# A change to a kernel

A Trainium2 kernel in raw Bass for eight cores. Each change is traced through the code before it is run; then its result is given, and at the end why.

## The inputs

From the reference program:

~~~python
kernel_name = 'mk_vit_tower_cls_d4_tok_img1024_r4_60f518'
~~~

The reference program's inputs, by name, type and shape, before any split over the cores:

~~~text
x: float32 [4, 5, 128, 128]
cls_tok: float32 [1, 1, 256]
L0_tok_W: float32 [320, 256]
L0_tok_gamma: float32 [256]
L0_attn_WQ: float32 [1024, 256]
L0_attn_bQ: float32 [1024]
L0_attn_WK: float32 [1024, 256]
L0_attn_bK: float32 [1024]
L0_attn_WV: float32 [1024, 256]
L0_attn_bV: float32 [1024]
L0_attn_WO: float32 [256, 1024]
L0_attn_bO: float32 [256]
L0_attn_Wg: float32 [1024, 256]
L0_attn_bg: float32 [1024]
L0_attn_alpha_logit: float32 [16, 64]
L0_attn_ln_gamma: float32 [256]
L0_attn_ln_beta: float32 [256]
L0_ffn_w1_shared: float32 [256, 1024]
L0_ffn_w2_shared: float32 [1024, 256]
L0_ffn_w1_routed: float32 [8, 256, 1024]
L0_ffn_w2_routed: float32 [8, 1024, 256]
L0_ffn_w_router: float32 [256, 8]
L1_attn_W_qkv: float32 [3072, 256]
L1_attn_b_qkv: float32 [3072]
L1_attn_W_o: float32 [256, 1024]
L1_attn_b_o: float32 [256]
L1_ffn_Wg: float32 [16, 256]
L1_ffn_W1: float32 [16, 256, 256]
L1_ffn_b1: float32 [16, 256]
L1_ffn_W2: float32 [16, 256, 256]
L1_ffn_b2: float32 [16, 256]
L1_ffn_W3: float32 [16, 256, 256]
L1_ffn_b3: float32 [16, 256]
L2_attn_Wq: float32 [256, 256]
L2_attn_Wk: float32 [256, 256]
L2_attn_Wv: float32 [256, 256]
L2_ffn_classifier_weight: float32 [40, 256]
L2_ffn_e_score_correction_bias: float32 [40]
L2_ffn_gate_up_proj: float32 [40, 256, 256]
L2_ffn_down_proj: float32 [32, 256, 128]
L3_attn_W_in: float32 [256, 1024]
L3_attn_W_delta: float32 [512, 512]
L3_attn_b_delta: float32 [512]
L3_attn_W_B: float32 [512, 16]
L3_attn_W_C: float32 [512, 16]
L3_attn_A_log: float32 [512, 16]
L3_attn_D_param: float32 [512]
L3_attn_W_out: float32 [512, 256]
L3_ffn_gate_w: float32 [8, 256]
L3_ffn_gate_b: float32 [8]
L3_ffn_w1: float32 [8, 1024, 256]
L3_ffn_b1: float32 [8, 1024]
L3_ffn_w2: float32 [8, 256, 1024]
L3_ffn_b2: float32 [8, 256]
~~~

## The kernel

This version passes the check below. Parts that the changes do not touch are left out, as marked.

~~~python
from contextlib import ExitStack
import numpy as np
import concourse.bass as bass
from concourse import mybir
P = 128
D = 256
C = D // P
CORES = 8
B = 4
N = 257
T = N + 1
OWN = 130
# ... lines 13 to 28 left out
DI, NS, KT = 512, 16, 4
# ... lines 30 to 71 left out
def build(nc, dram, out):
# ... lines 73 to 79 left out
    with ctx:
# ... lines 81 to 115 left out
        ps = ctx.enter_context(nc.psum_tensor("ps", [P, 8, BANK], f32))
# ... lines 117 to 135 left out
        def keep_clock(pe, n, x=mean_mat, bank=7):
            for _ in range(n):
                pe.matmul(ps[:, bank, 0:P], x, x, start=True, stop=True)
        class Norm:
# ... lines 140 to 150 left out
            def pe(self, pe):
# ... lines 152 to 156 left out
                keep_clock(pe, 2)
# ... lines 158 to 162 left out
                keep_clock(pe, 6)
# ... lines 164 to 226 left out
        def tok_pe(pe):
            pe.wait_ge(sem("tok_zero"), 1)
            keep_clock(pe, 19)
# ... lines 230 to 277 left out
        def a0_pe(pe):
            n0.pe(pe)
            pe.wait_ge(sem("const_in"), 16)
            keep_clock(pe, 3)
# ... lines 282 to 336 left out
            def mix(n):
                pe.wait_ge(sem("pair_vsb"), n + 1)
                if n == HP - 1:
                    keep_clock(pe, 10)
# ... lines 341 to 348 left out
            def output(n):
                if n == HP - 1:
                    keep_clock(pe, 4)
                pe.wait_ge(sem("pair_og"), n + 1)
                for d in range(C):
                    mm = pe.matmul(ps[:, 3 + 3 * d, 0:N], raw("a0", n)[:, 1024 + d * P:1024 + (d + 1) * P], og0, start=True, stop=True)
                mm.then_inc(sem("pair_y"), 1)
            project(0)
            keep_clock(pe, 5, bank=6)
            scores(0)
            project(1)
            for n in range(HP):
# ... lines 361 to 363 left out
                output(n)
# ... lines 365 to 523 left out
        class Layer:
# ... lines 525 to 544 left out
            def total(self, n):
                f, p = self.f, self.p
                every, plain, split = f.units * f.groups, not f.gated, f.split
                return {"xs": len(parts(f.width)) * split, "wuhi": every * split, "wu": every * split, "wdhi": f.units * f.dn_parts * split, "wd": f.units * f.dn_parts * split,
                        "hps": every, "sig": every, "raw": every * f.gated, "raws": f.units * f.gated,
                        "hi": (f.units if f.gated else every) * split, "hid": (f.units if f.gated else every) * split, "out": f.units, "taken": f.units * plain,
                        "added": f.units if plain else 1, "logits": 1, "cw": 1, "cwps": 1, "cwt": 1, "rows_out": 16,
                        **{f"rows{i}": 16 * (i < len(self.chunks)) for i in range(4)},
                        "shifted": p in ("f0", "f2"), "prob": p != "f3", "zero": 2 * (p == "f2")}[n]
            def at(self, n, v):
                return self.sem(n), sum(x.total(n) for x in Layer.all[:self.index]) + v
# ... lines 556 to 558 left out
            def done(self):
                return self.at("added", self.total("added"))
# ... lines 561 to 749 left out
        class Gated(Layer):
# ... lines 751 to 773 left out
            def pe(self, pe):
# ... lines 775 to 777 left out
                for s in self.steps_range():
                    o = s - f.lag - 2
                    for g in range(f.groups):
# ... lines 781 to 787 left out
                        if g == 0 and 0 <= o < f.units:
                            if s > f.units:
                                self.wait(pe, "raw", f.units * f.groups)
                                keep_clock(pe, 2, bank=0)
                            self.output(pe, o)
                keep_clock(pe, 4, bank=0)
            def output(self, pe, o):
                f, w = self.f, self.f.width
                self.wait(pe, "wd", o + 1)
                self.wait(pe, "hid", o + 1)
                if o == 0:
                    self.wait(pe, "cwt", 1)
                if self.p == "f1" and o == 0:
                    for d in range(C):
                        pe.matmul(ps[:, 4 + d, 0:w], vec("f1_b2")[0:16, d * P:(d + 1) * P], self.cwt, start=True, stop=False)
                fresh, final = o == 0 and self.p != "f1", o == f.units - 1
                for d in range(C):
                    for m in range(f.mt):
                        mm = split3(pe, ps[:, 4 + d, 0:w], [x[:, m * D + d * P:m * D + (d + 1) * P] for x in self.wd[o % len(self.wd)]],
                                    [x[:, m, :] for x in self.hid[o % 3]], fresh and m == 0, final and m == f.mt - 1)
                mm.then_inc(self.sem("out"), 1)
# ... lines 809 to 881 left out
        class Plain(Layer):
# ... lines 883 to 908 left out
            def pe(self, pe):
# ... lines 910 to 951 left out
                if f.split:
                    keep_clock(pe, 11, bank=0)
# ... lines 954 to 1054 left out
        def a1_pe(pe):
# ... lines 1056 to 1085 left out
            def mix(n):
                pe.wait_ge(sem("pair_added"), HP + 1 + n + 1)
                if n == HP - 1:
                    keep_clock(pe, 7)
# ... lines 1090 to 1095 left out
            def output(n):
                if n == HP - 1:
                    keep_clock(pe, 4)
                pe.wait_ge(sem("pair_og"), HP + n + 1)
                for d in range(C):
                    mm = pe.matmul(ps[:, 3 + 3 * d, 0:N], raw("a1", n)[:, 768 + d * P:768 + (d + 1) * P], og1, start=True, stop=True)
                mm.then_inc(sem("pair_y"), 1)
# ... lines 1103 to 1106 left out
            for n in range(HP):
# ... lines 1108 to 1110 left out
                output(n)
# ... lines 1112 to 1231 left out
        def a2_pe(pe):
# ... lines 1233 to 1263 left out
            def score(n, bank):
# ... lines 1265 to 1274 left out
                if n >= 2:
                    keep_clock(pe, 2, bank=bank)
# ... lines 1277 to 1343 left out
            keep_clock(pe, 4, bank=2)
            final(1)
            keep_clock(pe, 10, bank=2)
# ... lines 1347 to 1380 left out
            take(QUADS - 1)
            b = FINAL2[1]
            act.wait_ge(sem("a2_f"), 2)
            act.activation(rc2[1], ps[:, b + 1, 0:N], ACT.Ln).then_inc(sem("a2_ln"), 1)
            act.wait_ge(sem("a2_ln"), 1)
            act.activation(rc2[1], rc2[1], ACT.Exp, scale=-1.0).then_inc(sem("a2_inv"), 1)
        def a2_dve(dve):
            n2.dve(dve)
            def taken_values():
                dve.wait_ge(sem("a2_vps"), 1)
                dve.wait_ge(sem("a2_zero"), 4)
                for t in range(2):
                    dve.tensor_copy(vt2[:, t, :, 0:ONE], ps[:, 0, t * D:(t + 1) * D].rearrange("p (h x) -> p h x", x=16))
                own_head = ident[0:HEADS, 0:HEADS]
                dve.tensor_copy(vr2[:, :, ONE], own_head)
                dve.tensor_tensor(vr2[:, :, 0:ONE], ps[0:HEADS, 1, 0:D].rearrange("p (h x) -> p h x", x=16), spread(own_head, 16), ALU.mult).then_inc(sem("a2_vsb"), 1)
            def last_token(j):
                dve.wait_ge(sem("a2_qk"), j + 1)
                heads = const("block16")[:, j * HEADS:(j + 1) * HEADS]
                dve.tensor_scalar(qlx2[:, j], spread(heads[:, H4 * j:H4 * (j + 1)], 32), q2[j][:, N - 1:N], None, ALU.mult)
                dve.tensor_scalar(kl2[:, j], heads, k2[j][:, N - 1:N], None, ALU.mult).then_inc(sem("a2_ql"), 1)
            def maxima(n, bank):
                if n == LAST:
                    dve.wait_ge(sem("a2_sl"), 1)
                    dve.tensor_reduce(ml2, ps[:, bank:bank + QUADS, 0:N], AX.X, ALU.max, negate=True).then_inc(sem("a2_ml"), 1)
                    return
                dve.wait_ge(sem("a2_s"), n + 1)
                dve.tensor_reduce(nmx2[:, n // 2, n % 2, :, ONE], ps[:, bank:bank + H4, 0:N], AX.X, ALU.max, negate=True).then_inc(sem("a2_m"), 1)
            def lowered(j):
                dve.wait_ge(sem("a2_ql"), j + 1)
                dve.wait_ge(sem("a2_ml"), 1)
                dve.scalar_tensor_tensor(q2[j][:, N - 1:N], const("k_one"), ml2[:, j:j + 1], q2[j][:, N - 1:N], ALU.mult, ALU.add)
                dve.wait_ge(sem("a2_t"), j + 1)
                dve.tensor_tensor(q2[j][:, 0:N - 1], q2[j][:, 0:N - 1], ps[:, 4 + j, 0:N - 1], ALU.add).then_inc(sem("a2_qm"), 1)
            def add(c):
                b = FINAL2[c]
                dve.wait_ge(sem("a2_f"), c + 1)
                if c == 0:
                    dve.reciprocal(rc2[0], ps[:, b + 1, 0:N]).then_inc(sem("a2_rc"), 1)
                dve.wait_ge(sem(("a2_rc", "a2_inv")[c]), 1)
                dve.tensor_tensor(zo2[c], ps[:, b, 0:N], rc2[c], ALU.mult).then_inc(sem("a2_zo"), 1)
                dve.wait_ge(sem("a2_zo"), c + 1)
                dve.tensor_tensor(HT[:, c, 0:N], HT[:, c, 0:N], zo2[c], ALU.add).then_inc(sem("a2_taken"), 1)
            taken_values()
            last_token(0)
            for n, (which, bank) in enumerate(PHASE1):
                maxima(which, bank)
                if n < 3:
                    last_token(n + 1)
            for j in range(QUADS):
                lowered(j)
            for k in range(f2.f.ahead):
                f2.low_up(dve, k, 0)
            add(0)
            add(1)
        def a2_pool(pool):
            pool.wait_ge(*f1.done())
            pool.memset(vt2[:, :, :, ONE:32], 0.0).then_inc(sem("a2_zero"), 1)
            pool.wait_ge(sem("a2_zero"), 1)
            pool.memset(vt2[:, :, :, ONE], 1.0).then_inc(sem("a2_zero"), 1)
            pool.memset(vr2, 0.0).then_inc(sem("a2_zero"), 1)
            pool.memset(nmx2, 0.0).then_inc(sem("a2_zero"), 1)
        h_a2 = (sem("a2_taken"), 2)
        f2 = Gated(FFNS[2], HT, h_a2)
        XP = XN2
        n3 = Norm(HT, XP, f2.done())
        ar = Arena(a3_floor)
        SCAN = N - 1
        PAIRS = NS // 2
        STEPS = KT * PAIRS
        u3, r3, d3 = ar.take("u3", KT, N), ar.take("r3", KT, OWN), ar.take("d3", KT, N)
        ab3, du3 = ar.take("ab3", KT, N), ar.take("du3", KT, N)
        y3 = [ar.take(f"y3{i}", OWN) for i in range(KT)]
        a3c, a3e = ar.take("a3c", KT * NS), ar.take("a3e", KT * NS)
        b03, h03, bt3 = ar.take("b03", NS), ar.take("h03", KT, NS), ar.take("bt3", 2, NS)
        dg3 = ar.take("dg3", 2, NS, P)
        dt3 = [ar.take(f"dt3{i}", 2, P) for i in range(2)]
        ct3 = ar.take("ct3", OWN)
        c3 = ar.take("c3", NS, OWN)
        dA3 = [ar.take(f"dA3{i}", 2, SCAN) for i in range(6)]
# ... lines 1461 to 1467 stand in the diff
        win3 = raw("a3_in").rearrange("p (k m) -> p k m", m=2 * DI)
        wde3 = raw("a3_delta").rearrange("p (k m) -> p k m", m=DI)
        own = slice(PRE, N)
        kept = slice(PRE - 1, SCAN)
        def res_out(m):
            return ps[:, 4 + m, 0:OWN]
        def c_out(j):
            return ps[:, 3 - j % 2, 0:2 * OWN]
        def y_out(ct):
            return ps[:, 1 + ct % 2, 0:OWN]
        def z_out(d):
            return ps[:, 3 - 2 * d, 0:OWN]
        def state_in(q):
            return ps[:, state_bank[q % BC_AHEAD], :].rearrange("p (n t) -> p n t", t=SCAN)
        bt_out = [ps[:, 1, t * NS:(t + 1) * NS] for t in range(2)]
        b0_out, ct_out = ps[:, 1, 2 * NS:3 * NS], ps[0:NS, 2, 0:OWN]
        delta_out, dt_out = ps[:, 0, 0:N], ps[:, 0, 0:2 * P]
        def a3_pe(pe):
            n3.pe(pe)
            pe.wait_ge(*n3.done())
            loaded(pe, "a3_in")
            for m in range(KT):
                for k in range(C):
                    mm = pe.matmul(ps[:, m, 0:N], win3[:, k, m * P:(m + 1) * P], XP[:, k, 0:N], start=(k == 0), stop=(k == C - 1))
                mm.then_inc(sem("a3_ups"), 1)
            for m in range(KT):
                for k in range(C):
                    mm = pe.matmul(res_out(m), win3[:, k, DI + m * P:DI + (m + 1) * P], XP[:, k, own], start=(k == 0), stop=(k == C - 1))
                mm.then_inc(sem("a3_rps"), 1)
            def delta(m):
                if m:
                    pe.wait_ge(sem("a3_dt"), m)
                for k in range(KT):
                    if m == 0:
                        pe.wait_ge(sem("a3_u"), k + 1)
                    mm = pe.matmul(delta_out, wde3[:, k, m * P:(m + 1) * P], u3[:, k, :], start=(k == 0), stop=(k == KT - 1))
                mm.then_inc(sem("a3_deps"), 1)
            def columns_of_b():
                for t in range(2):
                    for k in range(KT):
                        pe.matmul(bt_out[t], u3[:, k, 1 + t * P:1 + (t + 1) * P], wbc3[:, k, 0:NS], start=(k == 0), stop=(k == KT - 1))
                keep_clock(pe, 2, bank=3)
                for k in range(KT):
                    mm = pe.matmul(b0_out, u3[:, k, 0:1].broadcast_to([P, P]), wbc3[:, k, 0:NS], start=(k == 0), stop=(k == KT - 1))
                mm.then_inc(sem("a3_btps"), 1)
            def rows_of_c():
                for k in range(KT):
                    mm = pe.matmul(ct_out, wbc3[:, k, NS:2 * NS], u3[:, k, own], start=(k == 0), stop=(k == KT - 1))
                mm.then_inc(sem("a3_ctps"), 1)
            def spread_c(j):
                pe.wait_ge(sem("a3_ct"), 1)
                if j >= 2:
                    pe.wait_ge(sem("a3_cact"), j - 1)
                for i in range(2):
                    n = 2 * j + i
                    mm = pe.matmul(c_out(j)[:, i * OWN:(i + 1) * OWN], ident[:, n:n + 1].broadcast_to([P, P]), ct3, start=True, stop=True)
                mm.then_inc(sem("a3_cps"), 1)
            def turn_du(ct):
                pe.wait_ge(sem("a3_du"), ct + 1)
                for t in range(2):
                    mm = pe.transpose(dt_out[:, t * P:(t + 1) * P], du3[:, ct, 1 + t * P:1 + (t + 1) * P], ident)
                mm.then_inc(sem("a3_dtps"), 1)
            def inputs(q):
                ct, j = q // PAIRS, q % PAIRS
                if j == 0:
                    pe.wait_ge(sem("a3_dt"), ct + 1)
                if ct == 0:
                    if j < DG_LOW:
                        pe.wait_ge(sem("a3_dg_low"), 2 * (j + 1))
                    else:
                        pe.wait_ge(sem("a3_dg_high"), 2 * (j - DG_LOW + 1))
                if q == 0:
                    pe.wait_ge(sem("a3_r"), KT)
                if q >= BC_AHEAD:
                    pe.wait_ge(sem("a3_scan"), q - BC_AHEAD + 1)
                for t in range(2):
                    mm = pe.matmul(state_in(q)[:, :, t * P:(t + 1) * P], dt3[ct % 2][:, t, :], dg3[:, t, 2 * j:2 * j + 2, :], start=True, stop=True)
                mm.then_inc(sem("a3_dbu"), 1)
            def total(q):
                ct, j = q // PAIRS, q % PAIRS
                if j == 0:
                    if ct >= 2:
                        pe.wait_ge(sem("a3_y"), ct - 1)
                    pe.wait_ge(sem("a3_dD"), KT)
                    pe.matmul(y_out(ct), dD3[:, ct, :], u3[:, ct, own], start=True, stop=False)
                final = q == STEPS - 1
                pe.wait_ge(*((sem("a3_hl"), 1) if final else (sem("a3_hc"), q + 1)))
                rows = 1 if j % 2 and not final else 2
                for i in range(rows):
                    mm = pe.matmul(y_out(ct), ident, hb3[q % HB][:, i, kept], start=False, stop=(j == PAIRS - 1 and i == rows - 1))
                mm.then_inc(sem("a3_tot"), 1)
            def output(ct, d):
                pe.wait_ge(sem("a3_y"), ct + 1)
                mm = pe.matmul(z_out(d), wo3[:, ct, d * P:(d + 1) * P], y3[ct], start=(ct == 0), stop=(ct == KT - 1))
                if ct == KT - 1:
                    mm.then_inc(sem("a3_o"), 1)
            loaded(pe, "a3_delta")
            delta(0)
            loaded(pe, "a3_bcout")
            columns_of_b()
            turn_du(0)
            keep_clock(pe, 3, bank=3)
            inputs(0)
            inputs(1)
            rows_of_c()
            for q in range(BC_AHEAD):
                if q >= 2:
                    inputs(q)
# ... lines 1576 to 1582 stand in the diff
                    turn_du(q // PAIRS + 1)
                if q in (PAIRS - 3, 2 * PAIRS - 3):
# ... lines 1585 to 1598 stand in the diff
            n3.act(act)
            act.wait_ge(sem("ln_log"), n3.n + 1)
            act.activation(rs3, SQ[:, 0, 0:OWN], ACT.Exp, scale=-0.5).then_inc(sem("a3_rs"), 1)
            act.activation(a3e, vec("A_log"), ACT.Exp).then_inc(sem("a3_ae"), 1)
            for m in range(KT):
                act.wait_ge(sem("a3_ups"), m + 1)
                act.activation(u3[:, m, :], ps[:, m, 0:N], ACT.Silu).then_inc(sem("a3_u"), 1)
            for m in range(KT):
                act.wait_ge(sem("a3_rps"), m + 1)
                act.activation(r3[:, m, :], res_out(m), ACT.Silu).then_inc(sem("a3_r"), 1)
            ready_table(act, ACT.Exp)
            def softplus(m):
                e, b = ab3[:, m, :], vec("b_delta")[:, m:m + 1]
                act.wait_ge(sem("a3_deps"), m + 1)
                act.activation(e, delta_out, ACT.Abs, bias=b).then_inc(sem("a3_abs"), 1)
                if m:
                    act.activation(d3[:, m, :], delta_out, ACT.Relu, bias=b).then_inc(sem("a3_pre"), 1)
                act.wait_ge(sem("a3_abs"), m + 1)
                act.activation(e, e, ACT.Exp, scale=-1.0).then_inc(sem("a3_sp"), 1)
                act.wait_ge(sem("a3_sp"), 2 * m + 1)
                act.activation(e, e, ACT.Ln, bias=1.0).then_inc(sem("a3_sp"), 1)
            def decays(q):
                ct, j = q // PAIRS, q % PAIRS
                act.wait_ge(sem("a3_delta"), ct + 1)
                if q >= DA:
                    act.wait_ge(sem("a3_scan"), q - DA + 1)
                for i in range(2):
                    col = ct * NS + 2 * j + i
                    e = act.activation(dA3[q % DA][:, i, :], d3[:, ct, 1:N], ACT.Exp, scale=a3c[:, col:col + 1])
                e.then_inc(sem("a3_da"), 1)
            def take_turned(ct):
                act.wait_ge(sem("a3_dtps"), ct + 1)
                if ct >= 2:
                    act.wait_ge(sem("a3_dbu"), PAIRS * (ct - 1))
                act.copy(dt3[ct % 2], dt_out.rearrange("p (t d) -> p t d", d=P)).then_inc(sem("a3_dt"), 1)
            def take_c(j):
                act.wait_ge(sem("a3_cps"), j + 1)
                act.copy(c3[:, 2 * j:2 * j + 2, :], c_out(j).rearrange("p (n t) -> p n t", t=OWN)).then_inc(sem("a3_cact"), 1)
            softplus(0)
            act.wait_ge(sem("a3_a"), 1)
            C_WITH = {2: [0], 3: [1], 4: [2, 3], 5: [4], 6: [5], 7: [6, 7]}
            for q in range(STEPS):
                ct, j = q // PAIRS, q % PAIRS
                decays(q)
                if q == 0:
                    take_turned(0)
                for c in C_WITH.get(q, []):
                    take_c(c)
                if ct + 1 < KT and j == (3 if ct == 0 else 1):
                    softplus(ct + 1)
                if ct + 1 < KT and j == PAIRS - 1:
                    take_turned(ct + 1)
        def a3_dve(dve):
            first = const("first").bitcast(u32).rearrange("p (c t) -> p c t", t=OWN)
            n3.centre(dve)
            dve.wait_ge(sem("ln_sq"), n3.n + 1)
            dve.tensor_copy(XN[:, :, 0:OWN], XC[:, :, 0:OWN]).then_inc(sem("a3_xp"), 1)
            dve.wait_ge(sem("a3_xp"), 1)
            dve.copy_predicated(XC[:, :, own], first, XN[:, :, 0:OWN]).then_inc(sem("a3_xp"), 1)
            dve.wait_ge(sem("ln_rstd"), n3.n)
            dve.wait_ge(sem("a3_xp"), 2)
            dve.tensor_tensor(XP[:, :, 0:PRE], XC[:, :, 0:PRE], over(SQ[:, 1, 0:PRE], C), ALU.mult).then_inc(sem("ln_out"), 1)
            dve.wait_ge(sem("ln_rstd"), n3.n + 1)
            dve.wait_ge(sem("a3_rs"), 1)
            dve.wait_ge(sem("ln_out"), n3.n)
            dve.copy_predicated(SQ[:, 1, own], first[:, 0, :], rs3).then_inc(sem("a3_xp"), 1)
            dve.wait_ge(sem("a3_xp"), 3)
            dve.tensor_tensor(XP[:, :, own], XC[:, :, own], over(SQ[:, 1, own], C), ALU.mult).then_inc(sem("ln_out"), 1)
            dve.tensor_copy(HO[:, :, :], HT[:, :, own]).then_inc(sem("a3_ho"), 1)
            dve.wait_ge(sem("a3_ho"), 1)
            dve.copy_predicated(HO[:, :, :], first, HT[:, :, 0:OWN]).then_inc(sem("a3_ho"), 1)
            for ct in range(KT):
                dve.tensor_scalar(dD3[:, ct, :], ident, vec("D_param")[:, ct:ct + 1], None, ALU.mult).then_inc(sem("a3_dD"), 1)
            dve.wait_ge(sem("a3_ae"), 1)
            dve.tensor_scalar(a3c, a3e, -1.0, None, ALU.mult).then_inc(sem("a3_a"), 1)
            dve.memset(ct3, 0.0).then_inc(sem("a3_ctz"), 1)
            def softplus(m):
                dve.wait_ge(sem("a3_pre"), m + 1)
                dve.wait_ge(sem("a3_sp"), 2 * m + 2)
                dve.tensor_tensor(d3[:, m, :], d3[:, m, :], ab3[:, m, :], ALU.add).then_inc(sem("a3_delta"), 1)
            def first_values(m):
                dve.wait_ge(sem("a3_b0"), 1)
                dve.wait_ge(sem("a3_du"), m + 1)
                dve.tensor_scalar(h03[:, m, :], b03, du3[:, m, 0:1], None, ALU.mult).then_inc(sem("a3_h0"), 1)
            def diagonals(j):
                n = slice(2 * j, 2 * j + 2)
                dve.scalar_tensor_tensor(dg3[:, 0, n, :], over(ident, 2), const("late"), spread(bt_out[0][:, n], P), ALU.mult, ALU.mult).then_inc(sem("a3_dg_low"), 1)
                dve.tensor_tensor(dg3[:, 1, n, :], over(ident, 2), spread(bt_out[1][:, n], P), ALU.mult).then_inc(sem("a3_dg_low"), 1)
            def scan(q):
                ct, j = q // PAIRS, q % PAIRS
                dve.wait_ge(sem("a3_da"), q + 1)
                dve.wait_ge(sem("a3_dbu"), q + 1)
                if j == 0:
                    dve.wait_ge(sem("a3_h0"), ct + 1)
                if q >= HB:
                    dve.wait_ge(sem("a3_tot"), q - HB + 1)
                for i in range(2):
                    n = 2 * j + i
                    ins = dve.tensor_tensor_scan(hb3[q % HB][:, i, :], dA3[q % DA][:, i, :], state_in(q)[:, i, :], h03[:, ct, n:n + 1], ALU.mult, ALU.add)
                ins.then_inc(sem("a3_scan"), 1)
            def finish(ct):
                dve.wait_ge(sem("a3_tot"), PAIRS * (ct + 1))
                dve.wait_ge(sem("a3_r"), KT)
                dve.tensor_tensor(y3[ct], y_out(ct), r3[:, ct, :], ALU.mult).then_inc(sem("a3_y"), 1)
            dve.wait_ge(sem("a3_abs"), 1)
            dve.tensor_scalar(d3[:, 0, :], delta_out, vec("b_delta")[:, 0:1], 0.0, ALU.add, ALU.max).then_inc(sem("a3_pre"), 1)
            softplus(0)
            dve.wait_ge(sem("a3_delta"), 1)
            dve.tensor_tensor(du3[:, 0, :], d3[:, 0, :], u3[:, 0, :], ALU.mult).then_inc(sem("a3_du"), 1)
            dve.wait_ge(sem("a3_btps"), 1)
            dve.tensor_scalar(bt3[:, 0, :], bt_out[0], const("late"), None, ALU.mult).then_inc(sem("a3_bt"), 1)
            dve.tensor_copy(bt3[:, 1, :], bt_out[1]).then_inc(sem("a3_bt"), 1)
            diagonals(0)
            dve.tensor_scalar(b03, b0_out, const("carry"), None, ALU.mult).then_inc(sem("a3_b0"), 1)
            first_values(0)
            diagonals(1)
            for q in range(STEPS):
                ct, j = q // PAIRS, q % PAIRS
                scan(q)
                if q == 1:
                    dve.wait_ge(sem("a3_ctps"), 1)
                    dve.wait_ge(sem("a3_ctz"), 1)
                    dve.tensor_copy(ct3[0:NS, :], ct_out).then_inc(sem("a3_ct"), 1)
                if ct + 1 < KT:
                    if j == (3 if ct == 0 else 2):
# ... lines 1724 to 1730 stand in the diff
            dve.wait_ge(sem("a3_cact"), PAIRS)
            dve.tensor_tensor(h[:, :, kept], h[:, :, kept], c3[:, 2 * PAIRS - 2:2 * PAIRS, :], ALU.mult).then_inc(sem("a3_hl"), 1)
            finish(KT - 1)
            dve.wait_ge(sem("a3_ho"), 2)
            for d in range(C):
                dve.wait_ge(sem("a3_o"), d + 1)
                ins = dve.tensor_tensor(HO[:, d, :], HO[:, d, :], z_out(d), ALU.add)
            ins.then_inc(sem("a3_added"), 1)
        def a3_pool(pool):
            def diagonals(j):
                n = slice(2 * j, 2 * j + 2)
                for t in range(2):
                    pool.tensor_tensor(dg3[:, t, n, :], over(ident, 2), spread(bt3[:, t, n], P), ALU.mult).then_inc(sem("a3_dg_high"), 1)
            pool.wait_ge(sem("a3_bt"), 2)
            for j in range(DG_LOW, DG_LOW + 3):
                diagonals(j)
            for q in range(STEPS - 1):
                ct, j = q // PAIRS, q % PAIRS
                pool.wait_ge(sem("a3_scan"), q + 1)
                if q < PAIRS:
                    pool.wait_ge(sem("a3_cact"), q + 1)
                h = hb3[q % HB]
                if j % 2:
                    pool.tensor_tensor(h[:, :, kept], h[:, :, kept], c3[:, 2 * j:2 * j + 2, :], ALU.mult).then_inc(sem("a3_hm"), 1)
                    pool.wait_ge(sem("a3_hm"), q // 2 + 1)
# ... lines 1756 to 1762 stand in the diff
                    diagonals(DG_LOW + 3 + q)
        h_a3 = (sem("a3_added"), 1)
        f3 = Plain(FFNS[3], HO, h_a3)
        def freed(k):
            what, u, _ = LOADS[k]
            return {"a0": (sem("pair_y"), u + 1), "a1": (sem("pair_y"), HP + u + 1), "a2": (sem("a2_proj"), 2 * QUADS), "a2v": (sem("a2_vps"), 1),
                    "f0_up": f0.at("wu", 4 * (u + 1)), "f0_dn": f0.at("wd", 4 * (u + 1)),
                    "f1_up": f1.at("wu", 2 * 2 * (u + 1)), "f1_dn": f1.at("wd", 4 * (u + 1)),
                    "f2_up": f2.at("wu", 4 * (u + 1)), "f2_dn": f2.at("wd", 8 * (u + 1)),
                    "a3_in": (sem("a3_rps"), KT), "a3_delta": (sem("a3_deps"), KT), "a3_bcout": (sem("a3_o"), C),
                    "f3_up": f3.at("hps", 4 * (u + 1)), "f3_dn": f3.at("out", u + 1)}[what]
        def source(k):
            what, u, _ = LOADS[k]
            return dram["w_" + what][u]
        block = ctx.enter_context(nc.Block())
        @block.sync
        def _(sp):
            tok_load(sp)
            rows_at = {PLACE[f"{x.p}_up", 0] + x.f.loads_first: x for x in (f0, f1, f2, f3)}
            for k, (_, _, words) in enumerate(LOADS):
                if k == 2:
                    const_load(sp)
                if k in rows_at:
                    rows_at[k].rows(sp)
                if k >= RING:
                    sp.wait_ge(*freed(k - RING))
                sp.dma_start(ring[:, k % RING, 0:words], source(k)).then_inc(sem(f"ring{k % RING}"), 16)
            sp.wait_ge(*f3.done())
            sp.dma_start(out.rearrange("(c p) t -> p c t", p=P), HO[:, :, :]).then_inc(sem("stored"), 16)
            sp.wait_ge(sem("stored"), 16)
        @block.tensor
        def _(pe):
            tok_pe(pe)
            tok_norm.pe(pe)
            a0_pe(pe)
            f0.pe(pe)
            a1_pe(pe)
            f1.pe(pe)
            a2_pe(pe)
            f2.pe(pe)
            a3_pe(pe)
            f3.pe(pe)
        @block.scalar
        def _(act):
            decay_act(act)
            tok_norm.act(act, lambda: first_powers(act))
            a0_act(act)
            f0.act(act)
            a1_act(act)
            f1.act(act)
            a2_act(act)
            f2.act(act)
            a3_act(act)
            f3.act(act)
        @block.vector
        def _(dve):
            tok_dve(dve)
            tok_norm.dve(dve)
            tok_cls(dve)
            a0_dve(dve)
            f0.dve(dve)
            a1_dve(dve)
            f1.dve(dve)
            a2_dve(dve)
            f2.dve(dve)
            a3_dve(dve)
            f3.dve(dve)
        @block.gpsimd
        def _(pool):
            a0_pool(pool)
            f0.pool(pool)
            a2_pool(pool)
            f2.pool(pool)
            a3_pool(pool)
            f3.pool(pool)
def constants(core):
    out = np.zeros((P, CONST_W), np.float32)
    r = np.arange(P)
    def put(name, v):
        a, b = CONSTS[name]
# ... lines 1843 to 1927 left out
    for core in range(CORES):
# ... lines 1929 to 1936 left out
~~~

## The check

Each version is built for the chip and then run in the instruction-level simulator with its race detector on. The run must end, and the outputs must be finite and agree with the reference within bounds. A version can fail by a data race, a semaphore race, a deadlock, NaN or inf, wrong values, a read of memory that it has not written, or a refusal by the build. The simulator fills memory that was never written with NaN and refuses most reads of bytes that still belong to an earlier tile.

## Change 1, to the kernel above

~~~diff
--- before.py
+++ after.py
@@ -1461,7 +1461,7 @@
         hb3 = [ar.take(f"hb3{i}", 2, SCAN) for i in range(8)]
         dD3, rs3 = ar.take("dD3", KT, P), ar.take("rs3", OWN)
         DA, HB = len(dA3), len(hb3)
-        BC_AHEAD, DG_LOW = 4, 2
+        BC_AHEAD, DG_LOW, SUM_LAG = 4, 2, 3
         state_bank = [4, 5, 6, 7]
         wbc3 = raw("a3_bcout")[:, 0:KT * 2 * NS].rearrange("p (k n) -> p k n", n=2 * NS)
         wo3 = raw("a3_bcout")[:, KT * 2 * NS:KT * 2 * NS + KT * D].rearrange("p (k d) -> p k d", d=D)
@@ -1576,7 +1576,7 @@
                 spread_c(q)
                 if q == 1:
                     delta(1)
-            for q in range(STEPS):
+            for q in range(STEPS + SUM_LAG - 1):
                 if q < PAIRS - BC_AHEAD:
                     spread_c(q + BC_AHEAD)
                 if q % PAIRS == 3 and q < STEPS - PAIRS:
@@ -1585,14 +1585,16 @@
                     delta(q // PAIRS + 2)
                 if q + BC_AHEAD < STEPS:
                     inputs(q + BC_AHEAD)
-                if q:
-                    total(q - 1)
-                if q % PAIRS == 3 and q > PAIRS:
+                if q == STEPS:
+                    for ct in range(KT - 1):
+                        output(ct, 1)
+                if q >= SUM_LAG:
+                    total(q - SUM_LAG)
+                if q % PAIRS == 5 and PAIRS < q < STEPS:
                     output(q // PAIRS - 1, 0)
-            for ct in range(KT - 1):
-                output(ct, 1)
+            keep_clock(pe, 3, bank=4)
             total(STEPS - 1)
-            keep_clock(pe, 4, bank=7)
+            keep_clock(pe, 3, bank=4)
             for d in range(C):
                 output(KT - 1, d)
         def a3_act(act):
@@ -1724,7 +1726,7 @@
                         softplus(ct + 1)
                     if j == 6:
                         first_values(ct + 1)
-                if j == 4 and ct:
+                if j == 5 and ct:
                     finish(ct - 1)
             h = hb3[(STEPS - 1) % HB]
             dve.wait_ge(sem("a3_scan"), STEPS)
@@ -1756,7 +1758,7 @@
                     pool.tensor_tensor(h[:, 0, kept], h[:, 0, kept], h[:, 1, kept], ALU.add).then_inc(sem("a3_hc"), 1)
                 else:
                     pool.tensor_tensor(h[:, :, kept], h[:, :, kept], c3[:, 2 * j:2 * j + 2, :], ALU.mult).then_inc(sem("a3_hc"), 1)
-                if ct + 1 < KT and j == 1:
+                if ct + 1 < KT and j == (3 if ct == 0 else 2):
                     pool.wait_ge(sem("a3_delta"), ct + 2)
                     pool.tensor_tensor(du3[:, ct + 1, :], d3[:, ct + 1, :], u3[:, ct + 1, :], ALU.mult).then_inc(sem("a3_du"), 1)
                 if q < PAIRS - DG_LOW - 3:
~~~

### Trace

1. The hunks in order.
 - Constants: adds `SUM_LAG = 3`. No allocation changes.
 - PE loop header: `range(STEPS)` becomes `range(STEPS + SUM_LAG - 1)`, which is 34 trips.
 - PE loop body: `total` now lags by 3 and `output(ct, 1)` for ct 0..2 moves to q = 32. `output(q // PAIRS - 1, 0)` moves to q % 8 == 5, and the `keep_clock` calls use bank 4. This touches banks 1 to 4, `a3_tot`, `a3_y` and `a3_o`.
 - DVE: `finish(ct - 1)` moves from j == 4 to j == 5.
 - Pool: the `du3` product moves from j == 1 to j == 3 (ct 0) or j == 2 (ct 1, 2). This touches `a3_du`.

2. Index coverage, with PAIRS = 8, STEPS = 32, HB = 8, BC_AHEAD = 4. `total(q - 3)` runs for q = 3..33, giving 0..30, and `total(31)` follows outside. Each step is summed once, in order. `inputs(q + 4)` stops at q = 27. `turn_du` runs at q = 3, 11, 19 and `delta` at 5 and 13. At q = 32 and 33, q % 8 is 0 and 1, so neither repeats. `output(., 0)` runs at q = 13, 21, 29 with ct 0, 1, 2. The guard `q < STEPS` is harmless.

3. Does the larger lag starve the scans? `scan(q)` waits `a3_tot >= q - 7`, that is `total(q - 8)`, issued on PE trip q - 5. It also waits `a3_dbu >= q + 1`, from `inputs(q)` on trip q - 4. PE trip p waits `a3_scan >= p + 1` in `inputs(p + 4)`, which is `scan(p)`. That scan needs PE trips p - 4 and p - 5 only. `total(p - 3)` waits `a3_hc >= p - 2`, so pool step p - 3, which needs `scan(p - 3)`. Trip p = 8: scan(8) needs total(0) from trip 3 and inputs(8) from trip 4. No cycle here.

4. Startup, where several engines interlock.
 - PE trip 0: `spread_c(4)` needs `a3_cact >= 3`, met by ACT at q = 4. ACT first runs softplus(1) at q = 3, which needs `a3_deps >= 2` from `delta(1)` before the loop.
 - `inputs(4)` needs dg_high 6, the three pool diagonals issued before its loop. `inputs(5)`, `inputs(6)` and `inputs(7)` need 8, 10, 12 from pool steps 0, 1, 2. These need scans 1, 2, 3 and cact 1, 2, 3.
 - PE trip 3: `spread_c(7)` needs cact 6, ACT q = 6, whose `decays(6)` needs scan 1. Its `take_c(5)` needs cps 6, issued on trip 1.
 - All of these are available.

5. Does the later `du3` deadlock with `turn_du`? On trip 3, `turn_du(1)` waits `a3_du >= 2`. Pool step 3 needs scan 4, cact 4 and `a3_delta >= 2`. Scan(3) used inputs(3) from before the loop. DVE softplus(1) follows scan(3) and needs only ACT's softplus(1). Pool never waits on `a3_tot`. So trip 3 proceeds, ACT q = 7 gets `a3_dtps >= 2`, and `inputs(8)` on trip 4 gets `a3_dt >= 2`.
 Middle trip: pool step 10 waits `a3_delta >= 3`. DVE supplies it after scan(10), from inputs(10) on trip 6. ACT's softplus(2) at q = 9 uses `delta(2)` from trip 5. `turn_du(2)` comes on trip 11. The last case is pool 18, then trip 19. `first_values` at j == 6 (q = 6, 14, 22) waits `a3_du` values produced by pool steps 3, 10, 18, all free to finish.

6. Bank 0: can `turn_du(2)` overwrite `delta_out` still being read? `a3_du >= 3` implies `a3_delta >= 3`, which waits on `a3_pre` and `a3_sp`, so both ACT reads are over. `delta(m)` waits `a3_dt >= m`, closing the reverse direction. The move only delays these events.

7. Bank 1, first sum: `total(0)` starts a group where `bt_out` and `b0_out` lived. `inputs(1)` waited `a3_dg_low >= 4`, the last DVE read, and the `b03` read precedes it on the strict FIFO queue. Its increment stands earlier in the same VectorE queue.
 Bank 2: `total(8)` issues its D matmul before its own `a3_hc` wait. Could ACT still be reading `c_out(7)` or `c_out(5)`? `total(7)` already waited hc 8, and pool step 7 waited `a3_cact >= 8`. That covers banks 2 and 3.

8. Moved `finish`. finish(0) follows scan(13) and waits tot 8, total(7) on trip 10. Trip 13's `inputs(17)` needs only scan 14, so `output(0, 0)` can wait for `a3_y >= 1`. Trip 19's `total(16)` reopens bank 1 after `a3_y >= 1`. finish(1) follows scan(21), tot 16 comes on trip 18, and `total(24)` on trip 27 waits `a3_y >= 2` before reopening bank 2. finish(2) follows scan(29) and needs tot 24 from trip 26, while `output(2, 0)` waits on trip 29. While finish(2) reads bank 1, PE writes bank 2 or 3.

9. Trip 32: `output(0, 1)` starts a group in bank 1 but itself waits only `a3_y >= 1`. Does it collide with finish(2) reading `y_out(2)` there? Trip 29 already made PE wait `a3_y >= 3`. The open group of ct = 3 is in bank 2, so clearing the written bits of bank 1 leaves it intact. `z_out(0)` accumulates alone in bank 3 from trip 13, and `z_out(1)` alone in bank 1 from trip 32.

10. `keep_clock(pe, 3, bank=4)`: bank 4 held `state_in(28)`, read by scan(28). `total(30)` on trip 33 waited hc 31, pool step 30, `a3_scan >= 31`. So scan(28) is over. Scan(31), possibly live, reads bank 7, which is untouched until later. `mean_mat` is the default operand used by earlier calls. The later reuse by f3 is partly left out, but PE matmuls complete in program order and `a3_o` follows these matmuls.

11. Buffer reuse: `hb3[q % 8]` is rewritten by scan(q + 8) only after `a3_tot >= q + 1`. The final slot 7 is held until total(31), gated by `a3_hl`; slot 7's previous use, total(23), is covered by tot 24 before scan(31). The final sum takes two rows, matching DVE's product without an add.

12. Weighing: no cycle, uncovered overwrite or lost sum appears. The riskiest new access is the bank 4 `keep_clock`, closed by `a3_hc` in `total(30)` through pool's `pool.wait_ge(sem("a3_scan"), q + 1)`. Next is `output(0, 1)` in bank 1, closed by trip 29's `a3_y` wait. The forecast is a pass.

Verdict before the run: it passes the check (chance of passing: 93 in 100).

### Result

The version passed the check. It also gave the right result on a Trainium2 chip.

## Why change 1 passed

A near version failed with a data race:

~~~text
PsumBankConflict: PSUM bank conflict (core 0): PE WRITE(ps) and the earlier DVE READ(ps) both use PSUM bank 7, partitions 0-31, and nothing orders them: the earlier instruction is DVE instruction #957 and engine PE is only synchronized with DVE instructions through #955.
[cut]
~~~

From that version to this one:

~~~diff
--- before.py
+++ after.py
@@ -1593,7 +1593,7 @@
                 if q % PAIRS == 5 and PAIRS < q < STEPS:
                     output(q // PAIRS - 1, 0)
-            keep_clock(pe, 2, bank=7)
+            keep_clock(pe, 3, bank=4)
             total(STEPS - 1)
-            keep_clock(pe, 4, bank=7)
+            keep_clock(pe, 3, bank=4)
             for d in range(C):
                 output(KT - 1, d)
~~~

The most exposed place is the `keep_clock` just before `total(STEPS - 1)`. It is not behind the `a3_hl` wait, so the last scan may still be running. With `state_bank = [4, 5, 6, 7]`, that scan, `scan(31)`, reads bank 7, and `scan(28)` read bank 4.

At that point the latest cover is `total(30)`. It waits for `a3_hc` of 31, which Pool gives only after `pool.wait_ge(sem("a3_scan"), q + 1)` with q = 30. That covers scans 0 to 30, so bank 4 is free and bank 7 is not. The code's counts decide this, together with the Trainium skill's rule in "PSUM — Partial Sum Buffer": two engines must not access one bank and quadrant at once.

The near version had `keep_clock(pe, 2, bank=7)` there. Its message names a PE write and a DVE read in bank 7, with PE synchronized only through #955. Each scan step issues two instructions, so #957 is likely the second half of `scan(31)` and #955 the second half of `scan(30)`. The source lines are not named in the message.

The near version's second call, also on bank 7, follows `total(STEPS - 1)`. There the `a3_hl` wait sits behind `dve.wait_ge(sem("a3_scan"), STEPS)`. The same wait protected the single bank 7 call in the passing kernel.

The trace in hindsight. The forecast was right. Step 10 decided it: it placed `state_in(28)` in bank 4, a possibly live `scan(31)` in bank 7, and the cover at `a3_scan` of 31.

Step 8 is false in "While finish(2) reads bank 1, PE writes bank 2 or 3". `finish(2)` can start once trip 26 has issued `total(23)` and that sum has completed. Trip 27 then issues `inputs(31)`, which writes bank 7 and needs only `a3_scan` of 28. Bank 7 is therefore possible. Bank 3 is not, because `output(2, 0)`, the next write there, waits for `a3_y` of 3, which `finish(2)` itself gives. PE still does not write bank 1, so the conclusion stands.

Step 10's remark on later use by f3 rested partly on left-out lines. The pass in the simulator settles that doubt for the checker, and the separate chip run gave the right result.

To carry over. When filler matmuls move ahead of a final wait, find which PSUM bank the last unfinished reader uses, and count which reader steps the waits already passed on PE cover.
